# A change to a kernel

A Trainium2 kernel in Tile. Each change is traced through the code before it is run; then its result is given, and at the end why.

## The inputs

From the reference program:

~~~python
kernel_name = 'mk_conv_attn_hybrid_d4_conv_nchw128_1f9ecd'
~~~

The reference program's inputs, by name, type and shape:

~~~text
x: float32 [4, 128, 64, 64]
L0_conv_proj_w: float32 [128, 128]
L0_conv_in_proj_w: float32 [512, 128]
L0_conv_conv_w: float32 [256, 1, 4]
L0_conv_conv_b: float32 [256]
L0_conv_x_proj_w: float32 [40, 256]
L0_conv_dt_proj_w: float32 [256, 8]
L0_conv_dt_proj_b: float32 [256]
L0_conv_A_log: float32 [256, 16]
L0_conv_D: float32 [256]
L0_conv_out_proj_w: float32 [128, 256]
L1_conv_W_fc: float32 [128, 128]
L1_conv_b_fc: float32 [128]
L1_conv_gamma: float32 [128]
L1_conv_beta: float32 [128]
L2_attn_W: float32 [384, 128]
L2_attn_b: float32 [384]
L2_ffn_gate_w: float32 [64, 128]
L2_ffn_gate_b: float32 [64]
L2_ffn_weight1: float32 [64, 129, 512]
L2_ffn_weight2: float32 [64, 513, 128]
L3_attn_Wq: float32 [128, 128]
L3_attn_bq: float32 [128]
L3_attn_Wk: float32 [128, 128]
L3_attn_bk: float32 [128]
L3_attn_Wv: float32 [128, 128]
L3_attn_bv: float32 [128]
L3_ffn_gate_w: float32 [64, 128]
L3_ffn_gate_b: float32 [64]
L3_ffn_weight1: float32 [64, 129, 512]
L3_ffn_weight2: float32 [64, 513, 128]
~~~

## The kernel

This version passes the check below. Parts that the changes do not touch are left out, as marked.

~~~python
from contextlib import ExitStack
import concourse.bass as bass
import concourse.tile as tile
from concourse import mybir
from concourse._compat import with_exitstack
F32 = mybir.dt.float32
F16 = mybir.dt.float16
FP8 = mybir.dt.float8e4
AF = mybir.ActivationFunctionType
ALU = mybir.AluOpType
AX = mybir.AxisListType
PSUM = bass.MemoryType.PSUM
DRAM = bass.MemoryType.DRAM
P = 128
B = 4
C = 128
N = 4096
CH = 512
NCH = N // CH
NB = N // P
# ... lines 21 to 23 left out
def bc(ap, n):
    return ap.unsqueeze(1).to_broadcast([ap.shape[0], n, ap.shape[1]])
def bc_last(ap, n):
    return ap.unsqueeze(len(ap.shape)).to_broadcast([*ap.shape, n])
class Net:
    def __init__(self, tc, a):
        self.tc, self.nc, self.a = tc, tc.nc, a
    def setup(self, ctx):
        nc, tc, a = self.nc, self.tc, self.a
        k = ctx.enter_context(tc.tile_pool(name="const", bufs=1))
        cst = k.tile([P, 3 * P + 2], F32, tag="cst", name="cst")
        nc.sync.dma_start(cst, a["consts"])
        self.ident = cst[:, 0:P]
# ... lines 37 to 41 left out
        nc.vector.tensor_copy(self.sel.rearrange("p (i m) -> p i m", m=32), bc_last(self.ident[0:4, 0:4], 32))
        self.ones = k.tile([P, P], F32, tag="ones", name="ones")
        nc.vector.memset(self.ones, 1.0)
        self.eps = k.tile([P, 1], F32, tag="eps", name="eps")
        nc.vector.memset(self.eps, 1e-5)
        self.stats = k.tile([P, B, NCH, 6], F32, tag="stats", name="stats")
        self.bn = k.tile([P, 4], F32, tag="bn", name="bn")
        dram = ctx.enter_context(tc.tile_pool(name="dram", bufs=1, space=DRAM))
        self.x1 = [dram.tile([P, N], F32, tag=f"x1_{b}", name=f"x1_{b}") for b in range(B)]
        self.hg = [dram.tile([P, N], F32, tag=f"hg_{b}", name=f"hg_{b}") for b in range(B)]
    def transposed(self, psum, out, src):
        p, f = src.shape
        ps = psum.tile([P, CH], F32, tag="ps", name="ps_tr")
        self.nc.tensor.transpose(ps[:f, :p], src, self.ident[:p, :p])
        self.nc.vector.tensor_copy(out, ps[:f, :p])
    def layers01(self):
        nc, tc, a = self.nc, self.tc, self.a
        DS, DR, T = 16, 8, CH
        NT = N // T
# ... lines 61 to 68 stand in the diff
            bcp = ctx.enter_context(tc.tile_pool(name="l0bc", bufs=4))
# ... lines 70 to 80 stand in the diff
            dtT = wp.tile([DR, 2, P], F32, tag="dtT", name="dtT")
# ... lines 82 to 87 stand in the diff
            gb = wp.tile([P, 2], F32, tag="gb1", name="gb1")
            top = wp.tile([P, 1], F32, tag="top", name="top")
            with tc.tile_pool(name="l0t", bufs=2) as tp0:
                pw = tp0.tile([P, P], F32, tag="pw", name="pw", bufs=1)
                nc.sync.dma_start(pw, a["L0_conv_proj_w"])
                iw = tp0.tile([P, 4, P], F32, tag="iw", name="iw", bufs=1)
                nc.sync.dma_start(iw, a["L0_conv_in_proj_w"].rearrange("(k p) c -> p k c", p=P))
                xw = tp0.tile([40, 2 * P], F32, tag="xw", name="xw", bufs=1)
                nc.sync.dma_start(xw, a["L0_conv_x_proj_w"])
                dw = tp0.tile([P, 2, DR], F32, tag="dw", name="dw", bufs=1)
                nc.sync.dma_start(dw, a["L0_conv_dt_proj_w"].rearrange("(k p) r -> p k r", p=P))
                ow = tp0.tile([P, 2 * P], F32, tag="ow", name="ow", bufs=1)
                nc.sync.dma_start(ow, a["L0_conv_out_proj_w"])
                nc.scalar.dma_start(vec[:, :, 0:4], a["L0_conv_conv_w"].rearrange("(k p) j -> p k j", p=P))
                for i, n in enumerate(("conv_b", "dt_proj_b", "D")):
                    nc.scalar.dma_start(
                        vec[:, :, 4 + i : 5 + i], a[f"L0_conv_{n}"].rearrange("(k p) x -> p k x", p=P)
                    )
                nc.scalar.dma_start(A, a["L0_conv_A_log"].rearrange("(k p) n -> p k n", p=P))
# ... lines 107 to 112 stand in the diff
                        tT = tp0.tile([P, P], F32, tag="tT", name="tapwT")
                        self.transposed(ps, tT, t)
                        pp = ps.tile([P, CH], F32, tag="ps", name="ps_w")
                        nc.tensor.matmul(pp[:, :P], pw, tT, start=True, stop=True)
                        nc.vector.tensor_copy(wc[:, h, j, :], pp[:, :P])
                    tT = tp0.tile([P, P], F32, tag="tT", name="zwT")
                    self.transposed(ps, tT, iw[:, 2 + h, :])
                    pp = ps.tile([P, CH], F32, tag="ps", name="ps_w")
                    nc.tensor.matmul(pp[:, :P], pw, tT, start=True, stop=True)
                    nc.vector.tensor_copy(wz[:, h, :], pp[:, :P])
                    self.transposed(ps, xpT[:, h, :], xw[:, h * P : (h + 1) * P])
                    self.transposed(ps, dtT[:, h, :], dw[:, h, :])
# ... lines 125 to 133 left out
                nc.scalar.activation(t, wf, AF.Abs, accum_out=sw[:, 0:1])
                nc.scalar.activation(sw[:, 1:2], bcol, AF.Abs)
                nc.vector.scalar_tensor_tensor(top, sw[:, 0:1], 128.0, sw[:, 1:2], ALU.mult, ALU.add)
                nc.vector.tensor_scalar(top, top, 1.0 / TOP, 1e-30, ALU.mult, ALU.max)
                nc.vector.reciprocal(sw[:, 0:1], top)
                nc.vector.tensor_scalar(wf, wf, sw[:, 0:1], None, ALU.mult)
                self.transposed(ps, wT, wf)
                nc.vector.tensor_scalar(bcol, bcol, sw[:, 0:1], None, ALU.mult)
                t = tp0.tile([P, P], F32, tag="tT", name="diagb")
                nc.vector.tensor_scalar(t, self.ident, bcol, None, ALU.mult)
# ... lines 144 to 149 stand in the diff
                def load():
                    xt = s["xt"] = w2.tile([P, T + 3], F32, tag="xt", name="xt")
                    if c == 0:
                        nc.vector.memset(xt[:, 0:3], 0.0)
                        nc.sync.dma_start(xt[:, 3:], a["x"][b, :, 0:T])
                    else:
# ... lines 156 to 193 stand in the diff
                ap = bass.AP(
                    tensor=bcd.tensor, offset=bcd[n : n + 1, :].offset, ap=[[0, P], [DS * T, 2], [1, T]]
                )
                nc.sync.dma_start(bt, ap)
            def drive(s, n):
# ... lines 199 to 236 stand in the diff
                po = ps.tile([P, T], F32, tag="ps", name="ps_o")
                for h in range(2):
                    nc.tensor.matmul(po, opT[:, h, :], xc[:, h, :], start=h == 0, stop=h == 1)
                nc.vector.tensor_tensor(x1, po, s["xt"][:, 3:], ALU.add)
                nc.vector.bn_stats(self.stats[:, b, c, :], x1)
                nc.scalar.dma_start(self.x1[b][:, c * T : (c + 1) * T], x1)
            def layer0():
                todo = [before(b, c) for b in range(B) for c in range(NT)]
                for f in todo[0][1]:
# ... lines 246 to 251 stand in the diff
                for i in range(count):
                    k, n = divmod(i, DS)
                    if i + 2 < count:
                        rows(*at(i + 2))
# ... lines 256 to 278 stand in the diff
            nc.vector.memset(xs[:, :, 2 * P + 1 :], 0.0)
            es = wp.tile([P, NB, 2, P], F16, tag="es", name="es")
            ident8 = wp.tile([P, P], FP8, tag="ident8", name="ident8")
            nc.vector.tensor_copy(ident8, self.ident, saturate=False)
            rdeg = wp.tile([P, NB], F32, tag="rdeg", name="rdeg")
# ... lines 284 to 289 stand in the diff
                rstd = tp.tile([P, 1], F32, tag="rstd", name="rstd")
                nmr = tp.tile([P, 1], F32, tag="nmr", name="nmr")
                pg = ps.tile([P, CH], F32, tag="ps", name="ps_gm")
                nc.tensor.matmul(pg[:, :1], self.group, mv[:, 0:1], start=True, stop=True)
                nc.vector.tensor_copy(gm, pg[:, :1])
                nc.vector.tensor_tensor(nmr, mv[:, 0:1], gm, ALU.subtract)
                nc.vector.tensor_tensor(nmr, nmr, nmr, ALU.mult)
                nc.vector.tensor_tensor(nmr, nmr, mv[:, 1:2], ALU.add)
                pg = ps.tile([P, CH], F32, tag="ps", name="ps_gv")
                nc.tensor.matmul(pg[:, :1], self.group, nmr, start=True, stop=True)
                nc.scalar.activation(rstd, pg[:, :1], AF.Sqrt, bias=self.eps)
                nc.vector.reciprocal(rstd, rstd)
                nc.vector.scalar_tensor_tensor(nmr, gm, -1.0, rstd, ALU.mult, ALU.mult)
                xn = []
                for c in range(NCH):
                    x = wp.tile([P, CH], F32, tag=f"xn{c}", name="xn")
                    nc.sync.dma_start(x, self.x1[b][:, c * CH : (c + 1) * CH])
                    nc.scalar.activation(x, x, AF.Identity, scale=rstd, bias=nmr)
                    xn.append(x)
                def squares(c):
                    sq = tp.tile([P, CH], F32, tag="sq", name="sq")
                    nc.scalar.activation(sq, xn[c], AF.Square)
                    return sq
                def tokens(c):
                    sq = squares(c)
                    pc = ps.tile([P, CH], F32, tag="ps", name="ps_hc")
                    for v in range(4):
                        nc.tensor.matmul(
                            pc[:, v : v + 1], sq[:, v * P : (v + 1) * P], self.ones[:, 0:1], start=True, stop=True
                        )
                    nc.vector.tensor_scalar(hc[:, 4 * c : 4 * c + 4], pc[:, :4], 0.5, -HALF, ALU.mult, ALU.add)
                    pe = ps.tile([P, CH], F32, tag="ps", name="ps_e")
# ... lines 322 to 326 left out
                    nc.vector.tensor_tensor(xe, pe.rearrange("p (i c) -> p i c", c=P), bc(bfc, 4), ALU.add)
                    hi = xs[:, 4 * c : 4 * c + 4, 0:P]
                    nc.scalar.copy(hi, xe)
                    nc.gpsimd.tensor_tensor(xs[:, 4 * c : 4 * c + 4, P + 1 : 2 * P + 1], xe, hi, ALU.subtract)
                def row(c):
                    ph = ps.tile([P, CH], F32, tag="ps", name="ps_hb")
                    nc.tensor.matmul(ph, self.ones, squares(c), start=True, stop=True)
                    hb = tp.tile([P, CH], F32, tag="hb", name="hb")
                    nc.vector.tensor_scalar(hb, ph, 0.5, -HALF, ALU.mult, ALU.add)
                    return hb
                def compare(inc, hb, c, v):
                    pq = ps.tile([P, CH], F32, tag="ps", name="ps_g")
# ... lines 339 to 341 left out
                    nc.vector.scalar_tensor_tensor(
                        inc[:, v, :], pq, hc[:, v : v + 1], hb, ALU.subtract, ALU.is_gt, saturate=False
                    )
                def turn(inc, src, c, v):
                    pt = ps.tile([P, CH], F32, tag="ps", name="ps_t8")
                    for k in range(4):
                        nc.tensor.matmul(
                            pt[:, k * P : (k + 1) * P], src[:, k, v % 4 * P : (v % 4 + 1) * P], ident8,
                            start=True, stop=True,
# ... lines 351 to 357 stand in the diff
                            start=v == 0, stop=v == NB - 1,
                        )
                    nc.scalar.copy(ed[:, i, :], pe[:, : P + 1])
                    nc.vector.tensor_tensor(ed[:, i, :], pe[:, P + 1 : 2 * P + 2], ed[:, i, :], ALU.add)
                    if i == 3:
                        rd = rdeg[:, 4 * c : 4 * c + 4]
# ... lines 364 to 373 stand in the diff
                    if c >= 0:
                        inc = tp.tile([P, NB, CH], FP8, tag="inc", name="inc")
                        if c > 1:
                            d = ip.tile([P, NB, CH], FP8, tag=f"inc{c}", name=f"inc{c}")
                        panels[c] = d if c > 1 else inc
# ... lines 379 to 388 stand in the diff
                                src = tp.tile([P, 4, CH], FP8, tag="strip", name="strip")
                                nc.sync.dma_start(src, panels[q][:, 4 * c : 4 * c + 4, :])
# ... lines 391 to 411 stand in the diff
                for c in range(NCH):
                    dg = ahead
                    if c < NCH - 1:
                        ahead = diagonals(c + 1)
                    inc = panels[c]
                    if c > 1:
                        inc = tp.tile([P, NB, CH], FP8, tag="inc", name="inc_v")
                        for q in range(4):
                            nc.sync.dma_start(inc[:, 8 * q : 8 * q + 8, :], panels[c][:, 8 * q : 8 * q + 8, :])
                    pr = ps.tile([P, CH], F32, tag="ps", name="ps_r")
                    nc.tensor.matmul(pr, self.ones, dg.rearrange("p i v -> p (i v)"), start=True, stop=True)
# ... lines 423 to 429 stand in the diff
                                pv, es[:, e, k, :], inc[:, e, :],
                                start=e == 0 and k == 0, stop=e == NB - 1 and k == 1,
# ... lines 432 to 441 stand in the diff
            l0 = layer0()
            for _ in range(states + LAG):
                next(l0)
            for b in range(B):
                l1 = layer1(b)
                if b < B - 1:
                    done = 0
                    for k in range(states):
                        next(l0, None)
                        while done * states < work * (k + 1):
# ... lines 452 to 455 left out
            nc.vector.bn_aggr(bn[:, 2:4], stats.rearrange("p b c s -> p (b c s)"))
            nc.scalar.activation(bn[:, 0:1], bn[:, 3:4], AF.Sqrt, bias=self.eps)
            nc.vector.reciprocal(bn[:, 0:1], bn[:, 0:1])
            nc.vector.tensor_tensor(bn[:, 0:1], bn[:, 0:1], gb[:, 0:1], ALU.mult)
            nc.vector.tensor_tensor(bn[:, 1:2], bn[:, 2:3], bn[:, 0:1], ALU.mult)
            nc.vector.tensor_tensor(bn[:, 1:2], gb[:, 1:2], bn[:, 1:2], ALU.subtract)
    def layer1_end(self):
        nc = self.nc
        with self.tc.tile_pool(name="l1e", bufs=3) as tp, self.tc.tile_pool(
            name="l1eps", bufs=4, space=PSUM
        ) as ps:
            for b in range(B):
                for c in range(4):
                    sl = slice(c * 1024, (c + 1) * 1024)
                    o = tp.tile([P, 1024], F32, tag="o", name="o")
                    nc.scalar.dma_start(o, self.hg[b][:, sl])
                    x = tp.tile([P, 1024], F32, tag="x", name="x")
                    nc.sync.dma_start(x, self.x1[b][:, sl])
                    nc.scalar.activation(o, o, AF.Silu, scale=self.bn[:, 0:1], bias=self.bn[:, 1:2])
                    nc.gpsimd.tensor_tensor(x, x, o, ALU.add)
                    for h in range(2):
                        pt = ps.tile([P, 4, P], F32, tag="tr", name="ps_x")
                        for i in range(4):
                            k = 4 * h + i
                            nc.tensor.transpose(pt[:, i, :], x[:, k * P : (k + 1) * P], self.ident)
                        k = 8 * c + 4 * h
                        (nc.vector.tensor_copy if h else nc.scalar.copy)(self.X[:, b, k : k + 4, :], pt)
    def ln_stats(self, sp, b, j0, n):
        nc, X = self.nc, self.X
        st = sp.tile([P, n, 6], F32, tag="lnst", name="lnst")
        for j in range(n):
            nc.vector.bn_stats(st[:, j, :], X[:, b, j0 + j, :])
        nm = sp.tile([P, n], F32, tag="lnnm", name="lnnm")
        rs = sp.tile([P, n], F32, tag="lnrs", name="lnrs")
        d = sp.tile([P, n], F32, tag="lnd", name="lnd")
        nc.vector.tensor_tensor(nm, st[:, :, 1], st[:, :, 4], ALU.add)
        nc.vector.tensor_tensor(d, st[:, :, 1], st[:, :, 4], ALU.subtract)
        nc.vector.tensor_tensor(rs, st[:, :, 2], st[:, :, 5], ALU.add)
        nc.vector.scalar_tensor_tensor(d, d, C / 4.0, d, ALU.mult, ALU.mult)
        nc.vector.tensor_tensor(rs, rs, d, ALU.add)
        nc.vector.tensor_scalar(nm, nm, -0.5, None, ALU.mult)
        nc.scalar.activation(rs, rs, AF.Sqrt, bias=self.eps, scale=1.0 / C)
        nc.vector.reciprocal(rs, rs)
        return nm, rs
    def normed(self, z, b, j, nm, rs, i):
        self.nc.vector.tensor_scalar(
            z, self.X[:, b, j, :], nm[:, i : i + 1], rs[:, i : i + 1], ALU.add, ALU.mult
        )
    def attn2(self):
        nc, tc, a, X = self.nc, self.tc, self.a, self.X
        G = 4
        with ExitStack() as ctx:
            wp = ctx.enter_context(tc.tile_pool(name="a2w", bufs=1))
            sp = ctx.enter_context(tc.tile_pool(name="a2s", bufs=4))
            tp = ctx.enter_context(tc.tile_pool(name="a2t", bufs=3))
            ps = ctx.enter_context(tc.tile_pool(name="a2ps", bufs=3, space=PSUM))
            sps = ctx.enter_context(tc.tile_pool(name="a2n", bufs=1, space=PSUM))
            wT = wp.tile([P, 3, P], F32, tag="wT", name="wT2")
            w = wp.tile([P, 3, P], F32, tag="w", name="w2")
            nc.sync.dma_start(w, a["L2_attn_W"].rearrange("(k p) c -> p k c", p=P))
            pt = ps.tile([P, 3, P], F32, tag="tr", name="ps_w2")
            for k in range(3):
                nc.tensor.transpose(pt[:, k, :], w[:, k, :], self.ident)
            nc.vector.tensor_copy(wT, pt)
            bias = wp.tile([P, 3 * P], F32, tag="bias", name="bias2")
            nc.sync.dma_start(bias, a["L2_attn_b_row"].to_broadcast([P, 3 * P]))
            def project(b, g, nm, rs):
                zT = tp.tile([P, G, P], F32, tag="zT", name="zT2")
                pt = ps.tile([P, G, P], F32, tag="tr", name="ps_z2")
                for i in range(G):
                    j = G * g + i
                    z = sp.tile([P, P], F32, tag="z", name="z2")
                    self.normed(z, b, j, nm, rs, j % 16)
                    nc.tensor.transpose(pt[:, i, :], z, self.ident)
                nc.scalar.copy(zT, pt)
                qkv = tp.tile([P, G, 3 * P + 1], F32, tag=f"qkv{b % 2}", name="qkv")
                nc.gpsimd.memset(qkv[:, :, 3 * P :], 1.0)
                for i in range(G):
                    pq = ps.tile([P, 3 * P], F32, tag="qkv", name="ps_qkv")
                    nc.tensor.matmul(pq, zT[:, i, :], wT.rearrange("p k c -> p (k c)"), start=True, stop=True)
                    nc.vector.tensor_tensor(qkv[:, i, : 3 * P], pq, bias, ALU.add)
                qk = qkv[:, :, : 2 * P]
                ex = tp.tile([P, G, 2 * P], F32, tag="ex", name="ex")
                nc.scalar.activation(ex, qk, AF.Relu, scale=-1.0)
                nc.scalar.activation(ex, ex, AF.Exp, scale=-1.0)
                nc.vector.scalar_tensor_tensor(qk, qk, 0.0, ex, ALU.max, ALU.add)
                return qkv
            def turned(b, qkv):
                qkT = tp.tile([P, G, 2, P], F32, tag=f"qkT{b % 2}", name="qkT")
                for h in range(2):
                    pt = ps.tile([P, 2, 2, P], F32, tag="tr", name="ps_qkT")
                    for i in range(2):
                        for k in range(2):
                            nc.tensor.transpose(
                                pt[:, i, k, :], qkv[:, 2 * h + i, k * P : (k + 1) * P], self.ident
                            )
                    nc.scalar.copy(qkT[:, 2 * h : 2 * h + 2, :, :], pt)
                return qkT
            def attend(b, g, qkv, qkT, pS, S):
                pa = ps.tile([P, G, P], F32, tag="tr", name="ps_a")
                for i in range(G):
                    nc.tensor.matmul(pa[:, i, :], qkT[:, i, 1, :], qkT[:, i, 0, :], start=True, stop=True)
                AT = tp.tile([P, G, P], F32, tag="AT", name="AT")
                nc.vector.tensor_tensor(AT, pa, bc(self.causal, G), ALU.mult)
                for h in range(2):
                    po = ps.tile([P, 2, 2 * P], F32, tag="qkv", name="ps_o2")
                    for i in range(2):
                        j, k = G * g + 2 * h + i, 2 * h + i
# ... lines 564 to 567 left out
                        if j < NB - 1:
# ... lines 569 to 572 left out
                            S = sp.tile([P, P + 1], F32, tag=f"S{b % 2}", name="S")
                            nc.scalar.copy(S, pS)
                    rd = sp.tile([P, 2], F32, tag="rd", name="rd")
                    nc.vector.tensor_scalar(rd, po[:, :, P], 1e-6, None, ALU.add)
                    nc.vector.reciprocal(rd, rd)
                    for i in range(2):
                        x = X[:, b, G * g + 2 * h + i, :]
                        nc.vector.scalar_tensor_tensor(
                            x, po[:, i, :P], rd[:, i : i + 1], x, ALU.mult, ALU.add
                        )
                return S
            for p in range(B // 2):
                pS = [sps.tile([P, P + 1], F32, tag=f"S{r}", name=f"ps_S{r}") for r in range(2)]
                S, st, ready = [None, None], {}, None
                for u in [*((g, r) for g in range(NB // G) for r in range(2)), None]:
                    now = ready
                    if u:
                        g, r = u
                        if g % 4 == 0:
                            st[r] = self.ln_stats(sp, 2 * p + r, G * g, 16)
                        ready = g, r, project(2 * p + r, g, *st[r])
# ... lines 594 to 597 left out
    def attn3(self):
# ... lines 599 to 601 left out
        scale = float(C) ** -0.5
        with ExitStack() as ctx:
            wp = ctx.enter_context(tc.tile_pool(name="a3w", bufs=1))
            xp = ctx.enter_context(tc.tile_pool(name="a3x", bufs=1))
            sp = ctx.enter_context(tc.tile_pool(name="a3s", bufs=4))
            tp = ctx.enter_context(tc.tile_pool(name="a3t", bufs=3))
            ps = ctx.enter_context(tc.tile_pool(name="a3ps", bufs=2, space=PSUM))
            wT = wp.tile([P, 3, P], F32, tag="wT", name="wT3")
            pt = ps.tile([P, 3, P], F32, tag="tr", name="ps_w3")
            for k, n in enumerate("qkv"):
                w = tp.tile([P, P], F32, tag="w", name="w3")
                nc.sync.dma_start(w, a[f"L3_attn_W{n}"])
                nc.tensor.transpose(pt[:, k, :], w, self.ident)
            nc.vector.tensor_copy(wT, pt)
            bq = wp.tile([P, 1], F32, tag="bq", name="bq")
            nc.sync.dma_start(bq, a["L3_attn_bq"])
            bkv = wp.tile([P, 2, P], F32, tag="bkv", name="bkv3")
            for k, n in enumerate("kv"):
                nc.sync.dma_start(bkv[:, k, :], a[f"L3_attn_b{n}"].to_broadcast([P, P]))
            for b in range(B):
# ... lines 622 to 624 left out
                for c in range(NCH):
                    if c % 4 == 0:
                        nm, rs = self.ln_stats(sp, b, 4 * c, 16)
                    zT = tp.tile([P, 4, P], F32, tag="zT", name="zT3")
                    pt = ps.tile([P, 4, P], F32, tag="tr", name="ps_z3")
                    for i in range(4):
                        z = sp.tile([P, P], F32, tag="z", name="z3")
                        self.normed(z, b, 4 * c + i, nm, rs, (4 * c + i) % 16)
                        nc.tensor.transpose(pt[:, i, :], z, self.ident)
                    nc.scalar.copy(zT, pt)
                    pp = ps.tile([P, CH], F32, tag="ps", name="ps_q")
                    nc.tensor.matmul(pp, wT[:, 0, :], zT.rearrange("p i c -> p (i c)"), start=True, stop=True)
                    nc.scalar.activation(qT[:, c * CH : (c + 1) * CH], pp, AF.Identity, bias=bq)
                    for h in range(2):
                        j = 4 * c + 2 * h
                        pp = ps.tile([P, 2, 2 * P], F32, tag="ps", name="ps_kv3")
# ... lines 641 to 645 left out
                        nc.vector.tensor_tensor(
                            kv[:, j : j + 2, :, :].rearrange("p i k c -> p i (k c)"), pp,
                            bc(bkv.rearrange("p k c -> p (k c)"), 2), ALU.add,
                        )
                        for i, m in enumerate((self.notfirst, self.notlast)):
                            nc.vector.tensor_scalar(ke[:, j + i, :], kv[:, j + i, 0, :], m, None, ALU.mult)
                for g in range(NW // 4):
                    pm = ps.tile([P, 4, P], F32, tag="pm", name="ps_win")
                    for i in range(4):
                        n = 4 * g + i
                        terms = [(kv[:, 2 * n, 0, :], 2 * n), (kv[:, 2 * n + 1, 0, :], 2 * n + 1)]
                        if n > 0:
                            terms += [(ke[:, 2 * n - 2, :], 2 * n - 2), (kv[:, 2 * n - 1, 0, :], 2 * n - 1)]
                        if n < NW - 1:
                            terms += [(kv[:, 2 * n + 2, 0, :], 2 * n + 2), (ke[:, 2 * n + 3, :], 2 * n + 3)]
                        for t, (kk, j) in enumerate(terms):
                            nc.tensor.matmul(
                                pm[:, i, :], kk, kv[:, j, 1, :], start=t == 0, stop=t == len(terms) - 1
                            )
                    M = tp.tile([P, 4, P], F32, tag="M", name="M")
                    nc.scalar.activation(M, pm, AF.Copy, scale=scale)
                    for h in range(2):
# ... lines 668 to 674 left out
                        nc.vector.tensor_tensor(X[:, b, j : j + 4, :], X[:, b, j : j + 4, :], po, ALU.add)
    def ffn(self, name, out=None):
        nc, tc, a, X = self.nc, self.tc, self.a, self.X
        EG = 4
        NG = E // EG
        M = 32
        with ExitStack() as ctx:
            wp = ctx.enter_context(tc.tile_pool(name="fw", bufs=1))
            big = ctx.enter_context(tc.tile_pool(name="fb", bufs=2))
            tp = ctx.enter_context(tc.tile_pool(name="ft", bufs=4))
            sp = ctx.enter_context(tc.tile_pool(name="fs", bufs=4))
            ew = ctx.enter_context(tc.tile_pool(name="fe", bufs=2))
            ps = ctx.enter_context(tc.tile_pool(name="fps", bufs=2, space=PSUM))
            aps = ctx.enter_context(tc.tile_pool(name="fa", bufs=2, space=PSUM))
            gw = wp.tile([E, P], F32, tag="gw", name="gw")
            nc.scalar.dma_start(gw, a[f"{name}_gate_w"])
            gwT = wp.tile([P, E], F32, tag="gwT", name="gwT")
            self.transposed(ps, gwT, gw)
            gb = wp.tile([P, 1], F32, tag="gb", name="gb")
            b2 = wp.tile([P, P], F32, tag="b2", name="b2")
# ... lines 695 to 697 left out
            pooled = wp.tile([P, E * B + M], F32, tag="pooled", name="pooled")
            nc.vector.memset(pooled[:, E * B :], 0.0)
            weights = []
            def load(g):
# ... lines 702 to 704 left out
                w2 = ew.tile([P, EG, 4, P], F32, tag="w2", name="w2f")
                nc.sync.dma_start(w2, a[f"{name}_weight2"][e0 : e0 + EG, 0:HF, :].rearrange("e (p c) o -> p e c o", c=4))
                b1 = ew.tile([EG, HF], F32, tag="b1", name="b1")
                nc.scalar.dma_start(b1, a[f"{name}_weight1"][e0 : e0 + EG, C, :])
                return w1, w2, b1
            route, dens = [], []
            for p in range(B // 2):
                lg = big.tile([P, N], F32, tag="lg", name="lg")
                zs = [[big.tile([P, 4, P], F32, tag="z", name="zf", bufs=17) for r in range(2)] for c in range(NCH)]
                for c in range(NCH):
                    pl = ps.tile([P, CH], F32, tag="ps", name="ps_l")
                    for r in range(2):
                        if c % 4 == 0:
                            if r == 0:
                                st = {}
                            st[r] = self.ln_stats(sp, 2 * p + r, 4 * c, 16)
                        pt = ps.tile([P, 4, P], F32, tag="tr", name="ps_t")
                        for i in range(4):
                            j = 4 * c + i
                            self.normed(zs[c][r][:, i, :], 2 * p + r, j, *st[r], j % 16)
                            nc.tensor.transpose(pt[:, i, :], zs[c][r][:, i, :], self.ident)
                        zT = tp.tile([P, 4, P], F32, tag="s", name="zTf")
                        (nc.vector.tensor_copy if r else nc.scalar.copy)(zT, pt)
# ... lines 728 to 730 left out
                    nc.scalar.activation(lg[:, c * CH : (c + 1) * CH], pl, AF.Identity, bias=gb)
                m8 = sp.tile([P, TOPK], F32, tag="m8", name="m8")
                nc.vector.max(m8, lg)
                ch = wp.tile([P, N], F32, tag="ch", name="ch")
                nc.vector.match_replace(ch, m8, lg, -3.0e38)
                nmax = sp.tile([P, 1], F32, tag="nmax", name="nmax")
                nc.vector.tensor_scalar(nmax, m8[:, 0:1], -1.0, None, ALU.mult)
                den = sp.tile([P, 1], F32, tag="den", name="den")
                nc.scalar.activation(lg, lg, AF.Exp, bias=nmax, accum_out=den)
                nc.scalar.activation(ch, ch, AF.Exp, bias=nmax)
                nc.vector.reciprocal(den, den)
                nc.vector.tensor_tensor(lg, lg, ch, ALU.subtract)
                route.append(lg)
                dens.append(den)
                pp = aps.tile([P, P], F32, tag="acc", name="ps_p")
                for c in range(NCH):
                    pt = ps.tile([P, 4, P], F32, tag="tr", name="ps_rt")
                    for i in range(4):
                        nc.tensor.transpose(pt[:, i, :], lg[:, (4 * c + i) * P : (4 * c + i + 1) * P], self.ident)
                    rt = tp.tile([P, 4, P], F32, tag="s", name="rt")
                    nc.scalar.copy(rt, pt)
                    for i in range(4):
                        j = 4 * c + i
                        for r in range(2):
                            nc.tensor.matmul(
                                pp[r * E : (r + 1) * E, :], rt[:, i, r * E : (r + 1) * E], zs[c][r][:, i, :],
                                start=j == 0, stop=j == NB - 1,
                            )
                pd = tp.tile([P, P], F32, tag="s2", name="pd", bufs=3)
                nc.vector.tensor_scalar(pd, pp, den, None, ALU.mult)
                pt = ps.tile([P, P], F32, tag="tr", name="ps_pt")
                nc.tensor.transpose(pt, pd, self.ident)
# ... lines 763 to 767 left out
            outT = wp.tile([P, B, E], F32, tag="outT", name="outT")
            for q in range(NG // 4):
                po = aps.tile([P, 4, P], F32, tag="acc", name="ps_eo")
                for k in range(4):
                    g = 4 * q + k
                    w1, w2, b1 = load(g)
                    ph = ps.tile([P, HF], F32, tag="ps", name="ps_h")
# ... lines 775 to 783 left out
                    for c in range(4):
                        nc.tensor.transpose(pt[:, c, :], h[:, c, :], self.ident)
                    hT = tp.tile([P, 4, P], F32, tag="s2", name="hT", bufs=3)
                    nc.vector.tensor_copy(hT, pt)
                    for c in range(4):
                        for i in range(EG):
                            nc.tensor.matmul(
                                po[i * M : (i + 1) * M, k, :], hT[:, c, i * M : (i + 1) * M], w2[:, i, c, :],
# ... lines 792 to 794 left out
                nc.scalar.copy(eo, po)
                pt = ps.tile([P, 4, P], F32, tag="tr", name="ps_oT")
                for k in range(4):
                    nc.tensor.transpose(pt[:, k, :], eo[:, k, :], self.ident)
# ... lines 799 to 816 left out
                            po = ps.tile([P, 4, P], F32, tag="ps", name="ps_f")
# ... lines 818 to 823 left out
                            po = ps.tile([P, CH], F32, tag="ps", name="ps_f")
# ... lines 825 to 858 left out
def kernel(**inputs):
# ... lines 860 to 879 left out
    arrays, aps = {}, {}
    for n, v in given.items():
        arrays[f"in_{n}"] = np.ascontiguousarray(v)
        aps[n] = nc.dram_tensor(f"in_{n}", v.shape, mybir.dt.from_np(v.dtype), kind="ExternalInput").ap()
# ... lines 884 to 888 left out
~~~

## The check

Each version is built for the chip and then run in the instruction-level simulator with its race detector on. The run must end, and the outputs must be finite and agree with the reference within bounds. A version can fail by a data race, a semaphore race, a deadlock, NaN or inf, wrong values, a read of memory that it has not written, or a refusal by the build. The simulator fills memory that was never written with NaN and refuses most reads of bytes that still belong to an earlier tile. Tile gives a tile its slot at its first write; tiles of one tag take their slots in the order in which the code first writes them, while other ready work may be reordered; a deadlock over slots is found when the kernel is built. The race detector takes semaphore waits and drains, with what follows from them, as order. Queue order serves between TensorE's matmuls and transposes, except in the row-tile case below; on another engine it does not order a compute instruction's write after an earlier compute instruction's read, whatever the distance. It also counts as data races, when nothing orders them, two engines on one PSUM bank and 32-partition quadrant, reads included; two matmuls from different row tiles of one tiling mode into one bank and quadrant; and two Pool instructions in which different Q7 cores both read or both write the same 16 partitions, the cores being counted from each operand's start partition. A wait on an engine's compute instruction covers its earlier compute instructions. Most reads of SBUF or PSUM bytes last written under another tensor's name are refused, padding included.

## Change 1, to the kernel above

~~~diff
--- before.py
+++ after.py
@@ -61,8 +61,9 @@
         HALF = 16.0 * 16.0 / 4.0
         TOP = 2.0**14
         W_ROW, W_TOK, W_CMP, W_TURN, W_EDGE, W_DEG, W_VERT = 1200, 1000, 850, 1000, 7700, 2048, 4096
-        SLOTS = (5, 7, 9, 11, 13)
-        LAG = 6 * 2
+        G = 8
+        TO_POOL = (1, 4, 6, 9, 12, 14)
+        LAG = 5 * 2
         with ExitStack() as ctx:
             wp = ctx.enter_context(tc.tile_pool(name="aw", bufs=1))
             w2 = ctx.enter_context(tc.tile_pool(name="l0p", bufs=2))
@@ -70,11 +71,8 @@
             tp = ctx.enter_context(tc.tile_pool(name="l1t", bufs=2))
             dp = ctx.enter_context(tc.tile_pool(name="l0d", bufs=3, space=DRAM))
             ip = ctx.enter_context(tc.tile_pool(name="l1i", bufs=1, space=DRAM))
-            ps = ctx.enter_context(tc.tile_pool(name="aps", bufs=2, space=PSUM))
-            eps = ctx.enter_context(tc.tile_pool(name="l1e", bufs=1, space=PSUM))
+            ps = ctx.enter_context(tc.tile_pool(name="aps", bufs=4, space=PSUM))
             aps = ctx.enter_context(tc.tile_pool(name="l0a", bufs=2, space=PSUM))
-            hps = ctx.enter_context(tc.tile_pool(name="l0h", bufs=1, space=PSUM))
-            yps = ctx.enter_context(tc.tile_pool(name="l0y", bufs=1, space=PSUM))
             wc = wp.tile([P, 2, 4, P], F32, tag="wc", name="wc")
             wz = wp.tile([P, 2, P], F32, tag="wz", name="wz")
             xpT = wp.tile([P, 2, 40], F32, tag="xpT", name="xpT")
@@ -82,6 +80,7 @@
             opT = wp.tile([P, 2, P], F32, tag="opT", name="opT")
             vec = wp.tile([P, 2, 7], F32, tag="vec", name="vec")
             A = wp.tile([P, 2, DS], F32, tag="A", name="A")
+            dD = wp.tile([P, 2, P], F32, tag="dD", name="dD")
             carry = wp.tile([P, DS, 2], F32, tag="carry", name="carry")
             wT = wp.tile([P, P], F32, tag="wT", name="wT")
             bfc = wp.tile([P, P], F32, tag="bfc", name="bfc")
@@ -107,6 +106,7 @@
                 nc.scalar.activation(A, A, AF.Exp)
                 nc.vector.tensor_scalar(A, A, -1.0, None, ALU.mult)
                 for h in range(2):
+                    nc.vector.tensor_scalar(dD[:, h, :], self.ident, vec[:, h, 6:7], None, ALU.mult)
                     for j in range(4):
                         t = tp0.tile([P, P], F32, tag="t", name="tapw")
                         nc.vector.tensor_scalar(t, iw[:, h, :], vec[:, h, j : j + 1], None, ALU.mult)
@@ -144,6 +144,16 @@
                 pp = ps.tile([P, CH], F32, tag="ps", name="ps_w")
                 nc.tensor.matmul(pp[:, :P], self.ones, t, start=True, stop=True)
                 nc.vector.tensor_copy(bfc, pp[:, :P])
+            late = ctx.enter_context(tc.tile_pool(name="late", bufs=1))
+            order = []
+            def act(i):
+                if order:
+                    tc.add_manual_dep(
+                        i.ins, order[-1].name,
+                        mybir.DependencyInfo(mybir.DependencyClass.NoSync, mybir.DependencyReason.DATA),
+                        reason="order",
+                    )
+                order[:] = [i.ins]
             def before(b, c):
                 s = dict(b=b, c=c)
                 t0 = c * T
@@ -156,38 +166,49 @@
                         nc.sync.dma_start(xt, a["x"][b, :, t0 - 3 : t0 + T])
                 def project():
                     xt = s["xt"]
+                    s["ps"] = [ps.tile([P, T], F32, tag="ps", name="ps_c") for h in range(2)]
+                    for h in range(2):
+                        for j in range(4):
+                            nc.tensor.matmul(
+                                s["ps"][h], wc[:, h, j, :], xt[:, j : j + T], start=j == 0, stop=j == 3
+                            )
+                def conv():
                     xc = s["xc"] = w2.tile([P, 2, T], F32, tag="xc", name="xc")
                     for h in range(2):
-                        pc = ps.tile([P, T], F32, tag="ps", name="ps_c")
-                        for j in range(4):
-                            nc.tensor.matmul(pc, wc[:, h, j, :], xt[:, j : j + T], start=j == 0, stop=j == 3)
-                        nc.scalar.activation(xc[:, h, :], pc, AF.Silu, bias=vec[:, h, 4:5])
+                        act(nc.scalar.activation(xc[:, h, :], s["ps"][h], AF.Silu, bias=vec[:, h, 4:5]))
                 def small():
                     xc = s["xc"]
-                    xd = s["xd"] = w2.tile([40, T], F32, tag="xd", name="xd")
-                    px = ps.tile([P, T], F32, tag="ps", name="ps_xd")
+                    px = s["px"] = ps.tile([P, T], F32, tag="ps", name="ps_xd")
                     for h in range(2):
                         nc.tensor.matmul(px[:40, :], xpT[:, h, :], xc[:, h, :], start=h == 0, stop=h == 1)
-                    nc.scalar.copy(xd, px[:40, :])
+                def rows_out():
+                    xd = s["xd"] = w2.tile([40, T], F32, tag="xd", name="xd")
+                    act(nc.scalar.copy(xd, s["px"][:40, :]))
                     bcd = s["bcd"] = dp.tile([2 * DS, T], F32, tag="bcd", name="bcd")
                     nc.scalar.dma_start(bcd, xd[DR:40, :])
                 def delta():
-                    xd = s["xd"]
-                    dl = s["dl"] = w2.tile([P, 2, T], F32, tag="dl", name="dl")
-                    sp = s["sp"] = w2.tile([P, 2, T], F32, tag="sp", name="sp", bufs=1)
+                    s["ps"] = [ps.tile([P, T], F32, tag="ps", name="ps_d") for h in range(2)]
                     for h in range(2):
-                        pd = ps.tile([P, T], F32, tag="ps", name="ps_d")
-                        nc.tensor.matmul(pd, dtT[:, h, :], xd[0:DR, :], start=True, stop=True)
-                        nc.scalar.activation(sp[:, h, :], pd, AF.Abs, bias=vec[:, h, 5:6])
-                        nc.scalar.activation(dl[:, h, :], pd, AF.Relu, bias=vec[:, h, 5:6])
-                    nc.scalar.activation(sp, sp, AF.Exp, scale=-1.0)
-                    nc.scalar.activation(sp, sp, AF.Ln, bias=1.0)
+                        nc.tensor.matmul(s["ps"][h], dtT[:, h, :], s["xd"][0:DR, :], start=True, stop=True)
+                def parts(h):
+                    if h == 0:
+                        s["dl"] = w2.tile([P, 2, T], F32, tag="dl", name="dl")
+                        s["sp"] = late.tile([P, 2, T], F32, tag="sp", name="sp")
+                    act(nc.scalar.activation(s["sp"][:, h, :], s["ps"][h], AF.Abs, bias=vec[:, h, 5:6]))
+                    act(nc.scalar.activation(s["dl"][:, h, :], s["ps"][h], AF.Relu, bias=vec[:, h, 5:6]))
+                def exp():
+                    act(nc.scalar.activation(s["sp"], s["sp"], AF.Exp, scale=-1.0))
+                def ln():
+                    act(nc.scalar.activation(s["sp"], s["sp"], AF.Ln, bias=1.0))
                 def inputs():
                     dl = s["dl"]
                     nc.gpsimd.tensor_tensor(dl, dl, s["sp"], ALU.add)
                     dx = s["dx"] = w2.tile([P, 2, T], F32, tag="dx", name="dx")
                     nc.gpsimd.tensor_tensor(dx, dl, s["xc"], ALU.mult)
-                return s, [load, project, small, delta, inputs]
+                return s, [
+                    load, project, conv, small, rows_out, delta, lambda: parts(0), lambda: parts(1), exp, ln,
+                    inputs,
+                ]
             def rows(s, n):
                 bcd = s["bcd"]
                 bt = s["bt", n] = bcp.tile([P, 2, T], F32, tag="bt", name="bt")
@@ -199,38 +220,65 @@
                 db = s["db", n] = w2.tile([P, 2, T], F32, tag="db", name="db")
                 nc.gpsimd.tensor_tensor(db, s["dx"], bc(s["bt", n][:, 0, :], 2), ALU.mult)
             def state(s, n, h):
-                c, db = s["c"], s["db", n]
+                b, c, db = s["b"], s["c"], s["db", n]
                 if h == 0:
-                    s["ho", n] = w2.tile([P, 2, T], F32, tag="ho", name="ho", bufs=5)
-                ho = s["ho", n]
-                dA = aps.tile([P, T], F32, tag="dA", name="dA")
-                nc.scalar.activation(dA, s["dl"][:, h, :], AF.Exp, scale=A[:, h, n : n + 1])
+                    s["hs"] = aps.tile([P, 2, T], F32, tag="hs", name="hs")
+                    s["ho", n] = w2.tile([P, 2, T], F32, tag="ho", name="ho", bufs=6)
+                hs, ho = s["hs"], s["ho", n]
+                ct = bc(s["bt", n][:, 1, :], 2)
+                split = b == 0 and n in TO_POOL
+                act(nc.scalar.activation(hs[:, h, :], s["dl"][:, h, :], AF.Exp, scale=A[:, h, n : n + 1]))
                 init = 0.0 if c == 0 else carry[:, n, h : h + 1]
-                hs = hps.tile([P, T], F32, tag="hs", name="hs")
-                nc.vector.tensor_tensor_scan(hs, dA, db[:, h, :], init, ALU.mult, ALU.add)
+                to = ho if split else hs
+                nc.vector.tensor_tensor_scan(to[:, h, :], hs[:, h, :], db[:, h, :], init, ALU.mult, ALU.add)
+                if h == 0:
+                    return
+                if split:
+                    if c < NT - 1:
+                        act(nc.scalar.copy(carry[:, n, :], ho[:, :, T - 1]))
+                    nc.gpsimd.tensor_tensor(ho, ho, ct, ALU.mult)
+                    return
                 if c < NT - 1:
-                    nc.vector.tensor_copy(carry[:, n, h : h + 1], hs[:, T - 1 :])
-                nc.vector.tensor_tensor(ho[:, h, :], hs, s["bt", n][:, 1, :], ALU.mult)
-                if n % 2 and h:
-                    nc.gpsimd.tensor_tensor(ho, ho, s["ho", n - 1], ALU.add)
+                    nc.vector.tensor_copy(carry[:, n, :], hs[:, :, T - 1])
+                nc.vector.tensor_tensor(ho, hs, ct, ALU.mult)
+                if b == 0 or n % G == 0:
+                    return
+                if n % G == 1:
+                    s["sum", n // G] = w2.tile([P, 2, T], F32, tag="ho", name="ho_s", bufs=6)
+                    nc.gpsimd.tensor_tensor(s["sum", n // G], ho, s["ho", n - 1], ALU.add)
+                else:
+                    nc.gpsimd.tensor_tensor(s["sum", n // G], s["sum", n // G], ho, ALU.add)
+            def skip(s):
+                s["y"] = [ps.tile([P, T], F32, tag="ps", name=f"ps_y{h}") for h in range(2)]
+                for h in range(2):
+                    nc.tensor.matmul(s["y"][h], dD[:, h, :], s["xc"][:, h, :], start=True, stop=False)
             def total(s, n):
-                if n == 1:
-                    s["y"] = [yps.tile([P, T], F32, tag=f"y{h}", name=f"y{h}") for h in range(2)]
+                if s["b"] == 0:
+                    if n == 0:
+                        skip(s)
+                    terms = [s["ho", n]]
+                elif n == DS - 1:
+                    skip(s)
+                    terms = [s["sum", k] for k in range(DS // G)]
+                else:
+                    return
                 for h in range(2):
-                    nc.tensor.matmul(s["y"][h], self.ident, s["ho", n][:, h, :], start=n == 1, stop=n == DS - 1)
+                    for k, t in enumerate(terms):
+                        nc.tensor.matmul(
+                            s["y"][h], self.ident, t[:, h, :],
+                            start=False, stop=n == DS - 1 and k == len(terms) - 1,
+                        )
+            def project_z(s):
+                s["pz"] = [ps.tile([P, T], F32, tag="ps", name="ps_z") for h in range(2)]
+                for h in range(2):
+                    nc.tensor.matmul(s["pz"][h], wz[:, h, :], s["xt"][:, 3:], start=True, stop=True)
             def gates(s):
-                zs = s["zs"] = w2.tile([P, 2, T], F32, tag="zs", name="zs", bufs=1)
+                zs = s["zs"] = late.tile([P, 2, T], F32, tag="zs", name="zs")
                 for h in range(2):
-                    pz = ps.tile([P, T], F32, tag="ps", name="ps_z")
-                    nc.tensor.matmul(pz, wz[:, h, :], s["xt"][:, 3:], start=True, stop=True)
-                    nc.scalar.activation(zs[:, h, :], pz, AF.Silu)
+                    act(nc.scalar.activation(zs[:, h, :], s["pz"][h], AF.Silu))
             def gate(s):
-                xc = s["xc"]
                 for h in range(2):
-                    nc.vector.scalar_tensor_tensor(
-                        xc[:, h, :], xc[:, h, :], vec[:, h, 6:7], s["y"][h], ALU.mult, ALU.add
-                    )
-                nc.gpsimd.tensor_tensor(xc, xc, s["zs"], ALU.mult)
+                    nc.vector.tensor_tensor(s["xc"][:, h, :], s["y"][h], s["zs"][:, h, :], ALU.mult)
             def after(s):
                 b, c, xc = s["b"], s["c"], s["xc"]
                 x1 = w2.tile([P, T], F32, tag="x1", name="x1", bufs=1)
@@ -246,6 +294,20 @@
                     f()
                 count = len(todo) * DS
                 at = lambda i: (todo[i // DS][0], i % DS)
+                slots = dict(zip((9, 12, 13, 15, 16, 18, 19, 20, 21, 22, 24), range(11)))
+                def steps(k, u):
+                    if k > 0:
+                        if u == 4:
+                            gate(todo[k - 1][0])
+                        if u == 7:
+                            after(todo[k - 1][0])
+                    if k < len(todo):
+                        if u == 9:
+                            project_z(todo[k][0])
+                        if u == 10:
+                            gates(todo[k][0])
+                    if k + 1 < len(todo) and u in slots:
+                        todo[k + 1][1][slots[u]]()
                 rows(*at(0))
                 rows(*at(1))
                 drive(*at(0))
@@ -256,23 +318,17 @@
                     if i + 1 < count:
                         drive(*at(i + 1))
                     state(*at(i), 0)
+                    steps(k, 2 * n)
                     yield
                     state(*at(i), 1)
-                    if n == 6:
-                        gates(todo[k][0])
-                    if n % 2 == 0 and i > 2:
-                        total(*at(i - 3))
-                    if k > 0 and n == 3:
-                        gate(todo[k - 1][0])
-                    if k > 0 and n == 5:
-                        after(todo[k - 1][0])
-                    if k + 1 < len(todo) and n in SLOTS:
-                        todo[k + 1][1][SLOTS.index(n)]()
+                    if i > 1:
+                        total(*at(i - 2))
+                    steps(k, 2 * n + 1)
                     yield
-                total(*at(count - 3))
+                total(*at(count - 2))
                 total(*at(count - 1))
-                gate(todo[-1][0])
-                after(todo[-1][0])
+                for u in (4, 7):
+                    steps(len(todo), u)
                 yield
             xs = wp.tile([P, NB, 2 * P + 2], F16, tag="xs", name="xs")
             nc.vector.memset(xs[:, :, P : P + 1], 1.0)
@@ -284,6 +340,15 @@
             hc = wp.tile([P, NB], F32, tag="hcl", name="hcl")
             stats = wp.tile([P, B, NCH, 6], F32, tag="stats1", name="stats1")
             def layer1(b):
+                waiting = []
+                def later(k, f):
+                    waiting.append([k, f])
+                def due():
+                    for w in list(waiting):
+                        w[0] -= 1
+                        if w[0] == 0:
+                            waiting.remove(w)
+                            w[1]()
                 mv = tp.tile([P, 2], F32, tag="mv", name="mv")
                 nc.vector.bn_aggr(mv, self.stats[:, b, :, :].rearrange("p c s -> p (c s)"))
                 gm = tp.tile([P, 1], F32, tag="gm", name="gm")
@@ -351,7 +416,7 @@
                         )
                     nc.scalar.copy(inc[:, v, :], pt, saturate=False)
                 def edges(inc, ed, c, i):
-                    pe = eps.tile([P, CH], F32, tag="e", name="ps_ed")
+                    pe = ps.tile([P, CH], F32, tag="ps", name="ps_ed")
                     for v in range(NB):
                         nc.tensor.matmul(
                             pe[:, : 2 * P + 2], inc[:, v, i * P : (i + 1) * P], xs[:, v, :],
@@ -364,10 +429,11 @@
                         nc.vector.tensor_scalar(rd, ed[:, :, P], 1.0, None, ALU.max)
                         nc.vector.reciprocal(rd, rd)
                         e = ed[:, :, :P]
+                        hi = es[:, 4 * c : 4 * c + 4, 0, :]
+                        lo = es[:, 4 * c : 4 * c + 4, 1, :]
                         nc.gpsimd.tensor_tensor(e, e, bc_last(rd, P), ALU.mult)
-                        hi = es[:, 4 * c : 4 * c + 4, 0, :]
-                        nc.scalar.copy(hi, e)
-                        nc.gpsimd.tensor_tensor(es[:, 4 * c : 4 * c + 4, 1, :], e, hi, ALU.subtract)
+                        later(2, lambda: nc.scalar.copy(hi, e))
+                        later(4, lambda: nc.gpsimd.tensor_tensor(lo, e, hi, ALU.subtract))
                 panels = [None] * NCH
                 last = None
                 for c in range(NCH - 1, -2, -1):
@@ -379,10 +445,12 @@
                         hb = row(c)
                         ed = tp.tile([P, 4, P + 1], F32, tag="ed", name="ed")
                         yield W_ROW
+                        due()
                     for q in range(8):
                         if c == NCH - 1:
                             tokens(q)
                             yield W_TOK
+                            due()
                         if 0 <= c < q:
                             src = last[0][:, 4 * c : 4 * c + 4, :]
                             if q > c + 1:
@@ -391,21 +459,24 @@
                             for v in range(4 * q, 4 * q + 4):
                                 turn(inc, src, c, v)
                                 yield W_TURN
+                                due()
                         elif c >= 0:
                             for v in range(4 * q, 4 * q + 4):
                                 compare(inc, hb, c, v)
                                 yield W_CMP
+                                due()
                         if c > 1:
                             nc.sync.dma_start(d[:, 4 * q : 4 * q + 4, :], inc[:, 4 * q : 4 * q + 4, :])
                         if last and q % 2:
                             edges(*last, c + 1, q // 2)
                             yield W_EDGE
+                            due()
                     last = (inc, ed)
                 def diagonals(c):
                     dg = tp.tile([P, 4, P], F32, tag="hb", name="dg")
                     for i in range(4):
-                        nc.gpsimd.tensor_scalar(
-                            dg[:, i, :], self.ident, rdeg[:, 4 * c + i : 4 * c + i + 1], None, ALU.mult
+                        nc.scalar.activation(
+                            dg[:, i, :], self.ident, AF.Copy, scale=rdeg[:, 4 * c + i : 4 * c + i + 1]
                         )
                     return dg
                 ahead = diagonals(0)
@@ -423,7 +494,8 @@
                     rb = tp.tile([P, CH], F32, tag="rb", name="rb")
                     nc.scalar.copy(rb, pr)
                     yield W_DEG
-                    pv = eps.tile([P, CH], F32, tag="e", name="ps_v")
+                    due()
+                    pv = ps.tile([P, CH], F32, tag="ps", name="ps_v")
                     for e in range(NB):
                         for k in range(2):
                             nc.tensor.matmul(
@@ -432,10 +504,15 @@
                             )
                         if e % 4 == 3:
                             yield W_VERT
+                            due()
                     nc.vector.scalar_tensor_tensor(rb, pv, top, rb, ALU.mult, ALU.mult)
                     nc.gpsimd.tensor_tensor(rb, rb, xn[c], ALU.add)
-                    nc.vector.bn_stats(stats[:, b, c, :], rb)
-                    nc.sync.dma_start(self.hg[b][:, c * CH : (c + 1) * CH], rb)
+                    def finish(c=c, rb=rb):
+                        nc.vector.bn_stats(stats[:, b, c, :], rb)
+                        nc.sync.dma_start(self.hg[b][:, c * CH : (c + 1) * CH], rb)
+                    later(3, finish)
+                for w in waiting:
+                    w[1]()
             work = NCH * (W_ROW + W_TOK + 4 * W_EDGE + W_DEG + 8 * W_VERT)
             work += NCH * (NCH + 1) // 2 * 4 * W_CMP + NCH * (NCH - 1) // 2 * 4 * W_TURN
             states = NT * DS * 2
~~~

### Trace

1. The diff in order.
   - Constants: `G = 8`, `TO_POOL`, and `LAG` goes from 12 to 10.
   - PSUM pools: "aps" goes to 4 buffers; `eps`, `hps` and `yps` go; "l0a" holds tag "hs".
   - New tile `dD` [P,2,P], written per h.
   - New pool "late" (tags sp, zs) and helper `act`, which chains ScalarE instructions.
   - `before` is split into 11 steps; "ps" tiles now live across steps.
   - `state` writes the exponential into PSUM `hs`, scans to `hs` or `ho`, and has a Pool path; tag "ho" has 6 buffers and gains `ho_s`.
   - `skip`, `total`, `project_z`, `gates` and `gate` now use "ps" slots.
   - `steps` gives a new timetable over u = 0..31.
   - `layer1`: `later`/`due` postpone the `es` writes and `finish`; `pe` and `pv` move to "ps"; `diagonals` moves to ScalarE.

2. PSUM space. A "ps" tile [P,512] fp32 is 2 KiB, one bank; four give 4 banks. `hs` [P,2,512] fp32 is 4 KiB, two banks; two buffers give 4. The total is 8, which the Trainium skill's page "PSUM — Partial Sum Buffer" gives as the bank count. Each matmul output stays in one bank.

3. Can the "ps" slots run out in program order? For b = 0, `y` takes two slots in `skip`, called by `total` with n = 0 at i = 16k+2, after u = 4. `gate` of chunk k-1 sits at u = 4, so the old pair is read before the new one is written. The rest of chunk k:
   - u = 7: `po`, one slot, read in `after` itself.
   - u = 9: `pz`, two, read at u = 10.
   - u = 12: `ps_c`, two, read at 13.
   - u = 15: `px`, one, read at 16.
   - u = 18: `ps_d`, two, read at 19 and 20.

   At most two stand beside `y`, so four suffice. For b > 0, `y` lives only from u = 3 to u = 4, and `layer1` holds one `pv` across yields: two plus one. The count closes.

4. Is layer 1 started after all of `self.stats[:, 0]` is written? `states` is 8*16*2 = 256, plus `LAG` 10 is 266 resumptions. The 266th stops at i = 132, after `steps(8, 9)`. `after(todo[7][0])` ran at u = 7 of k = 8. Closed.

5. New operands. `nc.gpsimd.tensor_tensor(ho, ho, ct, ALU.mult)` has SBUF operands only: in the split case the scan writes `ho`, not `hs`. `nc.vector.tensor_tensor(ho, hs, ct, ALU.mult)` takes one PSUM input and `bt` from SBUF, within the one-PSUM-input rule of that same skill page. The scan reads `hs` from PSUM and `db` from SBUF. `gate` reads `y` from PSUM and `zs` from SBUF. `dD` is written from `vec[:, h, 6:7]`, which the loop over "conv_b", "dt_proj_b", "D" fills at index 6 (i = 2). All legal.

6. Tag "ho" for b > 0: do `ho` n-1, `ho` n and a sum fit in six? At n = 15 the live ones are the two sums (n//8 = 0 and 1) and one or two `ho` tiles. The next chunk's n = 0 and n = 1 add two before `total(15)` at i = 16(k+1)+1 reads the sums; n = 1 also first-writes its own sum. That is sums 0 and 1, `ho` 0 and 1 and the new sum: five, with `ho` 15 already consumed in order. It closes.

7. The `act` chain: each call names the previous chained instruction, in code order. It agrees with the data order read in step 3, where every reader stands after its writer. No cycle appears, given that the first argument is the dependent one; the printed lines do not settle the direction.

8. `later` and `due`: are the postponed `es` writes issued before their readers? Writers, in `edges` at i == 3: `later(2, lambda: nc.scalar.copy(hi, e))` and `later(4, lambda: nc.gpsimd.tensor_tensor(lo, e, hi, ALU.subtract))`. Here `hi`/`lo` are `es[:, 4c:4c+4, 0/1, :]`. Closures are per call, so names do not slip. A middle trip: panel 4's `edges` with i = 3 runs at q = 7 of c = 3. Its own `due()` leaves 1 and 3. Then `row` and the compares of c = 2 give further `due()` calls: `hi` at the row, `lo` two compares later. Well before any read.

9. The last trip. At c = -1 there is no row, no compare and no turn, since each needs c >= 0. Only `edges(*last, 0, q // 2)` runs, at q = 1, 3, 5, 7. Panel 1's entries, left at 1 and 3 by c = 0, fire at q = 1 and q = 5. Panel 0's `edges` with i = 3 is at q = 7, the final one. It registers 2 and 4; `due()` after `yield W_EDGE` leaves 1 and 3. The panel loop ends.

10. Then the vertical loop with c = 0: `pr`, `rb`, `yield W_DEG`, `due()`. The counts become 0 and 2: `hi` for `es[:, 0:4, 0, :]` is issued, `lo` is not. Next comes `pv` with `for e in range(NB): for k in range(2)` and operand `es[:, e, k, :]`. For e = 0..3, k = 1 these read `es[:, 0:4, 1, :]`. The next `due()` is at e % 4 == 3, after e = 3 has been read: 1. At e = 7: 0, and only there is `lo` written.

11. Could another line write those bytes earlier? `es` is `wp.tile([P, NB, 2, P], F16, tag="es")` with one buffer; its printed writers are `hi` and `lo`. In the first `layer1(0)` no earlier pass exists, so `es[:, 0:4, 1, :]` has had no writer when `pv` reads it. Tile orders a write and a read of the same bytes as traced, so it cannot bring the later write forward: that write comes after the read in program order. For b > 0 the read would meet the previous batch's residue.

12. `finish(c=c, rb=rb)` binds its values and fires three `due()` calls later. The last c leaves one for `for w in waiting: w[1]()`. The tag "rb" has two buffers, so this closes.

13. Weighing: the banks, slots and timetable close. The certain fault on every schedule is in steps 9 to 11: stationary operands for e = 0..3, low part, are read in the first batch before anything has written them. A NaN in the product would only be its consequence. The forecast is failure by a read of unwritten memory.

Verdict before the run: it reads memory that it has not written, or goes out of bounds (chance of passing: 4 in 100).

### Result

The version read memory that it had not written, or went out of bounds.

~~~text
RuntimeError: Attempt to read data for sbuf tensor es_269 (id: 54) accessed memory that's uninitialized
~~~

## Trying a fix

Steps 9 to 11 found it: the `es` of the message is the stationary operand of `pv`, and panel 0's `later(4, ...)` leaves `es[:, 0:4, 1, :]` unwritten when e = 0 reads it. Panel 0 needs a count of 2; other panels can keep 4.

~~~diff
--- before.py
+++ after.py
@@ -434,5 +434,5 @@
                         nc.gpsimd.tensor_tensor(e, e, bc_last(rd, P), ALU.mult)
                         later(2, lambda: nc.scalar.copy(hi, e))
-                        later(4, lambda: nc.gpsimd.tensor_tensor(lo, e, hi, ALU.subtract))
+                        later(4 if c else 2, lambda: nc.gpsimd.tensor_tensor(lo, e, hi, ALU.subtract))
                 panels = [None] * NCH
                 last = None
~~~

For panel 0 both entries fall to 1 after `W_EDGE` and to 0 after the first `W_DEG`, `hi` first, since `due` walks the list in order. Both halves are therefore written before `pv`. Panels 1 to 7 keep their counts and finish earlier. No tile, bank or slot is added. What remains is a fault that the stop hid, in the vertical loop or in a later batch with the `ho_s` sums; the counts in steps 3 and 6 speak against a slot shortage. Chance of passing: 86 in 100.

The patched version passed the check.

The pass confirms that panel 0's `lo` is now written before `pv` reads it, and that no further fault was hidden in the simulator; the patched version was not run on a chip. The patch cures the fault, since the write itself precedes the reads and Tile orders them. It gives up the two-tick gap between `hi` and `lo` for panel 0 alone. The count of 2 still relies on at least two `due()` calls between the registration and the first `pv` matmul.

## Why change 1 failed

A matmul's read of SBUF bytes with no earlier writer is refused, and the check names a read of memory that the version has not written among the ways to fail. Tile orders a write and a read of the same bytes as the code traces them, so a write held back by a countdown is protected only if the code issues it before the first read. Before the change `edges` issued both `es` writes itself, ahead of the whole vertical loop. By the code a chip would be harmed (not run): batch 0 would multiply by whatever SBUF held, and later batches by the previous batch's low parts.

The trace in hindsight. Step 10 decided it, with the counts of step 9 and the missing earlier writer of step 11.

Step 7 rested on an assumption about which argument of `tc.add_manual_dep` depends on the other; the patched version keeps those calls and passes, so they make no cycle. That pass also supports, in the simulator, steps 2 to 6 and 12 on banks, slots, operands, start time and `finish`. The residue that step 11 names for batches after the first was not seen in a run, because the failing version stopped at bytes never written. The trace named no second fault.

To carry over. When writes are postponed by a countdown, count the ticks left after the last registration and compare them with the first read of those bytes in the next phase, above all where the trip that ends a loop skips most of the ticks.
